# A change to a kernel

A Trainium2 kernel in Tile. Each change is traced through the code before it is run; then its result is given, and at the end why.

## The reference

~~~python
import numpy as np
import jax
import jax.numpy as jnp
def _softmax(x, axis=-1):
    return jax.nn.softmax(x, axis=axis)
def _gelu(x):
    return jax.nn.gelu(x, approximate=True)
def _silu(x):
    return jax.nn.silu(x)
def _sigmoid(x):
    return jax.nn.sigmoid(x)
def _layernorm(x, axis=-1, eps=1e-05):
    m = jnp.mean(x, axis=axis, keepdims=True)
    v = jnp.var(x, axis=axis, keepdims=True)
    return (x - m) / jnp.sqrt(v + eps)
def _scatter_add(tgt, idx, src, axis=0):
    return tgt.at[idx].add(src)
def _segment_sum(src, seg, n):
    return jax.ops.segment_sum(src, seg, n)
kernel_name = 'mk_flamingo_gated_d1_seqx_r4_6940cc'
def setup_inputs(seed: int=0):
    np.random.seed(seed)
    _w = jnp.asarray
    def _rec_inputs():
        import jax
        import jax.numpy as jnp
        _rk = jax.random.key(seed)
        x = -0.0002928 + 1 * jax.random.normal(jax.random.fold_in(_rk, 1), (64, 128, 256), jnp.float32)
        _lenS = 128 - jax.random.randint(jax.random.fold_in(_rk, 7), (64,), 0, max(1, 128 // 4) + 1, jnp.int32)
        _lenS2 = 128 - jax.random.randint(jax.random.fold_in(_rk, 8), (64,), 0, max(1, 128 // 4) + 1, jnp.int32)
        _ctx_1024P = jax.random.normal(jax.random.fold_in(_rk, 11), (64, 16, 256), jnp.float32)
        _ctx_1024c = jax.random.dirichlet(jax.random.fold_in(_rk, 511), 0.3 * jnp.ones((16,), jnp.float32), (64, 128))
        _ctx_1024t = jnp.einsum('bsk,bkd->bsd', _ctx_1024c, _ctx_1024P)
        _ctx_1024t = _ctx_1024t * jax.lax.rsqrt(jnp.mean(jnp.square(_ctx_1024t)) + 1e-12) * 0.953939
        ctx_1024 = -1.39393e-06 + 0.999914 * (_ctx_1024t + 0.3 * jax.random.normal(jax.random.fold_in(_rk, 611), (64, 128, 256), jnp.float32))
        _validS = jnp.arange(128)[None, :] < _lenS[:, None]
        _validS2 = jnp.arange(128)[None, :] < _lenS2[:, None]
        _causal = jnp.tril(jnp.ones((128, 128), dtype=bool))
        mask_BxS2_ik0 = jnp.where(jnp.broadcast_to(_validS2[:, :], (64, 128)), 0, 1).astype(jnp.int32)
        _g = jax.random.normal(jax.random.fold_in(_rk, 9001), (2, 1), jnp.float32)
        _g = jnp.sign(_g) * jnp.maximum(jnp.abs(_g), 1.0) + (_g == 0) * 1.0
        g_xattn = _g[0]
        g_ffn = _g[1]
        return (x, ctx_1024, mask_BxS2_ik0, g_xattn, g_ffn)
    x, ctx_1024, mask_BxS2_ik0, g_xattn, g_ffn = _rec_inputs()
    def _L0_xattn_setup():
        import jax, jax.numpy as jnp
        import numpy as np
        NUM_HEADS = 16
        key = jax.random.key(seed)
        ks = jax.random.split(key, 10)
        B, S, D = (2, 512, 256)
        q = jax.random.normal(ks[0], (B, S, D), dtype=jnp.float32)
        k = jax.random.normal(ks[1], (B, S, D), dtype=jnp.float32)
        v = jax.random.normal(ks[2], (B, S, D), dtype=jnp.float32)
        mask = jax.random.randint(ks[3], (B, S), 0, 2, dtype=jnp.int32)
        scale = 0.02
        Wq = jax.random.normal(ks[4], (D, D), dtype=jnp.float32) * scale
        bq = jax.random.normal(ks[5], (D,), dtype=jnp.float32) * scale
        Wk = jax.random.normal(ks[6], (D, D), dtype=jnp.float32) * scale
        bk = jax.random.normal(ks[7], (D,), dtype=jnp.float32) * scale
        Wv = jax.random.normal(ks[8], (D, D), dtype=jnp.float32) * scale
        bv = jax.random.normal(ks[9], (D,), dtype=jnp.float32) * scale
        return {'q': q, 'k': k, 'v': v, 'mask': mask, 'Wq': Wq, 'bq': bq, 'Wk': Wk, 'bk': bk, 'Wv': Wv, 'bv': bv}
    _L0_xattn_all = _L0_xattn_setup()
    _L0_xattn_in = {k: v for k, v in _L0_xattn_all.items() if k in ('Wq', 'bq', 'Wk', 'bk', 'Wv', 'bv')}
    del _L0_xattn_all
    def _L0_ffn_setup():
        import jax, jax.numpy as jnp
        import numpy as np
        B, T, C, H, E = (4, 512, 256, 512, 8)
        CAPACITY_FACTOR = 1.0
        key = jax.random.key(seed)
        ks = jax.random.split(key, 5)
        scale = 0.02
        return {'x': jax.random.normal(ks[0], (B, T, C), dtype=jnp.float32), 'Wg': jax.random.normal(ks[1], (E, C), dtype=jnp.float32) * scale, 'W1': jax.random.normal(ks[2], (E, H, C), dtype=jnp.float32) * scale, 'W2': jax.random.normal(ks[3], (E, C, H), dtype=jnp.float32) * scale, 'W3': jax.random.normal(ks[4], (E, H, C), dtype=jnp.float32) * scale}
    _L0_ffn_all = _L0_ffn_setup()
    _L0_ffn_in = {k: v for k, v in _L0_ffn_all.items() if k in ('Wg', 'W1', 'W2', 'W3')}
    del _L0_ffn_all
    return {'x': x, 'ctx_1024': ctx_1024, 'mask_BxS2_ik0': mask_BxS2_ik0, 'g_xattn': g_xattn, 'g_ffn': g_ffn, 'L0_xattn_Wq': _L0_xattn_in['Wq'], 'L0_xattn_bq': _L0_xattn_in['bq'], 'L0_xattn_Wk': _L0_xattn_in['Wk'], 'L0_xattn_bk': _L0_xattn_in['bk'], 'L0_xattn_Wv': _L0_xattn_in['Wv'], 'L0_xattn_bv': _L0_xattn_in['bv'], 'L0_ffn_Wg': _L0_ffn_in['Wg'], 'L0_ffn_W1': _L0_ffn_in['W1'], 'L0_ffn_W2': _L0_ffn_in['W2'], 'L0_ffn_W3': _L0_ffn_in['W3']}
def reference(x, ctx_1024, mask_BxS2_ik0, g_xattn, g_ffn, L0_xattn_Wq, L0_xattn_bq, L0_xattn_Wk, L0_xattn_bk, L0_xattn_Wv, L0_xattn_bv, L0_ffn_Wg, L0_ffn_W1, L0_ffn_W2, L0_ffn_W3):
    import jax
    import jax.numpy as jnp
    def _L0_xattn_ref(q, k, v, mask, Wq, bq, Wk, bk, Wv, bv):
        import jax, jax.numpy as jnp
        import numpy as np
        NUM_HEADS = 16
        B, S, D = q.shape
        H = NUM_HEADS
        dh = D // H
        Qh = (q @ Wq + bq).reshape(B, S, H, dh)
        Kh = (k @ Wk + bk).reshape(B, S, H, dh)
        Vh = (v @ Wv + bv).reshape(B, S, H, dh)
        scores = jnp.einsum('bqhd,bkhd->bhqk', Qh, Kh) / jnp.sqrt(jnp.float32(10.0))
        scores = jnp.where(mask[:, None, None, :] == 0, jnp.float32(-1000000000.0), scores)
        probs = jax.nn.softmax(scores, axis=-1)
        out = jnp.einsum('bhqk,bkhd->bqhd', probs, Vh).reshape(B, S, D)
        return out
    def _L0_ffn_ref(x, Wg, W1, W2, W3):
        import jax, jax.numpy as jnp
        import numpy as np
        B, T, C, H, E = (4, 512, 256, 512, 8)
        CAPACITY_FACTOR = 1.0
        b, t, c = x.shape
        e = Wg.shape[0]
        n = b * t
        capacity = max(1, int(CAPACITY_FACTOR * n / e))
        x_flat = x.reshape(n, c)
        scores = (x_flat @ Wg.T).T
        top_vals, token_idx = jax.lax.top_k(scores, capacity)
        token_w = jax.nn.softmax(top_vals, axis=-1)
        xg = x_flat[token_idx]
        h = jax.nn.silu(jnp.einsum('eic,ehc->eih', xg, W1)) * jnp.einsum('eic,ehc->eih', xg, W3)
        y = jnp.einsum('eih,ech->eic', h, W2) * token_w[..., None]
        out = jnp.zeros_like(x_flat).at[token_idx.reshape(-1)].add(y.reshape(-1, c))
        return out.reshape(b, t, c)
    x = x + jnp.tanh(g_xattn[0]) * _L0_xattn_ref(_layernorm(x, axis=-1), ctx_1024, ctx_1024, mask_BxS2_ik0, L0_xattn_Wq, L0_xattn_bq, L0_xattn_Wk, L0_xattn_bk, L0_xattn_Wv, L0_xattn_bv)
    x = x + jnp.tanh(g_ffn[0]) * _L0_ffn_ref(_layernorm(x, axis=-1), L0_ffn_Wg, L0_ffn_W1, L0_ffn_W2, L0_ffn_W3)
    return x
_drawn_inputs = setup_inputs
def setup_inputs(seed=0):
    import zlib
    import numpy as np
    out = dict(_drawn_inputs(seed))
    spreads = {}
    factors = {'L0_xattn_Wq': 6.76,
     'L0_xattn_bq': 8.0,
     'L0_xattn_Wk': 6.787,
     'L0_xattn_bk': 8.0,
     'L0_xattn_bv': 3.638,
     'L0_ffn_Wg': 8.0,
     'L0_ffn_W1': 8.0,
     'L0_ffn_W2': 8.0,
     'L0_ffn_W3': 8.0}
    for name, (base, spread) in spreads.items():
        noise = np.random.default_rng([zlib.crc32(name.encode()), seed]).standard_normal(out[name].shape)
        drawn = base * np.exp(spread * noise) if base else spread * noise
        out[name] = jnp.asarray(drawn.astype(out[name].dtype))
    for name, factor in factors.items():
        out[name] = (out[name] * factor).astype(out[name].dtype)
    return out
~~~

## The kernel

This version passes the check below. Parts that the changes do not touch are left out, as marked.

~~~python
import math
from contextlib import ExitStack
import concourse.bass as bass
import concourse.tile as tile
from concourse import bass_isa, mybir
from concourse._compat import with_exitstack
from concourse.masks import make_identity
# ... lines 8 to 13 stand in the diff
AX = mybir.AxisListType
PSUM = bass.MemoryType.PSUM
DRAM = bass.MemoryType.DRAM
P = 128
B, S, D = 64, 128, 256
N = B * S
H, DH = 16, 16
E, HID = 8, 512
CAP = N // E
GB = 4
NG = B // GB
GT = GB * S
ROW = D + E
EPS = 1e-5
SCALE = 1.0 / math.sqrt(10.0)
FAR = 16384.0
@with_exitstack
def gated_xattn_moe_kernel(
    ctx: ExitStack,
    tc: tile.TileContext,
    x: bass.AP,
    ctxT: bass.AP,
    mask: bass.AP,
    g_xattn: bass.AP,
    g_ffn: bass.AP,
    wq: bass.AP,
    bq: bass.AP,
    wk: bass.AP,
    bk: bass.AP,
    wv: bass.AP,
    bv: bass.AP,
    wg: bass.AP,
# ... lines 46 to 48 left out
    consts: bass.AP,
    out: bass.AP,
):
    nc = tc.nc
# ... lines 53 to 80 stand in the diff
    nc.vector.memset(ones_bf, 1.0)
    before = cp.tile([P, P], F32, name="before")
    nc.gpsimd.memset(before, 1.0)
    nc.gpsimd.affine_select(
        out=before, in_=before, compare_op=ALU.is_gt, fill=0.0, base=0,
        pattern=[[1, P]], channel_multiplier=-1,
    )
    before_bf = cp.tile([P, P], BF16, name="before_bf")
# ... lines 89 to 96 stand in the diff
        w1_sb = wp.tile([P, 2, HID], F32, name="w1_sb", tag="w1")
        w3_sb = wp.tile([P, 2, HID], F32, name="w3_sb", tag="w3")
        w2_sb = wp.tile([P, HID // P, D], F32, name="w2_sb", tag="w2")
        nc.sync.dma_start(out=w1_sb, in_=w1[e])
# ... lines 101 to 103 left out
    def split_expert(e):
        pairs = []
        for i, t in enumerate(wts.pop(e)):
            h = wp.tile(list(t.shape), F32R, name=f"wh{i}", tag=f"wh{i}")
            l = wp.tile(list(t.shape), F32R, name=f"wl{i}", tag=f"wl{i}")
            for c in range(2):
                cs = slice(c * t.shape[1] // 2, (c + 1) * t.shape[1] // 2)
                nc.scalar.copy(h[:, cs], t[:, cs])
# ... lines 112 to 306 stand in the diff
    lo = cp.tile([P, E, B], BF16, name="lo")
    hi = cp.tile([P, E, B], BF16, name="hi")
    it8 = cp.tile([P, E], BF16, name="it8")
    it128w = cp.tile([P, P, 16], BF16, name="it128w")
    tile0 = cp.tile([P, B], BF16, name="tile0")
    part = cp.tile([P, 1], F32, name="part")
    with tc.tile_pool(name="sel", bufs=1) as sl, tc.tile_pool(
        name="sel2", bufs=2
    ) as sl2, tc.tile_pool(name="ps_sel", bufs=1, space=PSUM) as ps_sel, tc.tile_pool(
        name="ps_cnt", bufs=2, space=PSUM
    ) as ps_cnt:
# ... lines 318 to 321 left out
        nc.gpsimd.iota(tile0, pattern=[[P, B]], base=0, channel_multiplier=0,
# ... lines 323 to 325 left out
        carry = sl.tile([P, E, B], F32, name="carry")
        nc.gpsimd.memset(carry, 1.0)
        nc.gpsimd.memset(carry[:, :, 0:1], 0.0)
        def wide(t):
            return t.unsqueeze(2).to_broadcast([P, E, B])
        top = sl.tile([P, E], F32, name="top")
        nc.vector.tensor_reduce(top, scores, AX.X, ALU.max)
        gtop = sl.tile([P, E], F32, name="gtop")
        nc.gpsimd.partition_all_reduce(gtop, top, P, bass_isa.ReduceOp.max)
        ex = sl.tile([P, E, B], F32, name="ex")
        nc.vector.tensor_tensor(ex, scores, wide(gtop), ALU.subtract)
        nc.scalar.activation(ex, ex, AF.Exp)
        exT = sl.tile([P, B, E], F32, name="exT")
        nc.scalar.copy(exT, ex.rearrange("p e t -> p t e"))
        nc.sync.dma_start(
            out=table[:, D:ROW].rearrange("(t p) e -> p t e", p=P), in_=exT
        )
        def reached(thr):
            cmp = sl2.tile([P, E, B], F32, name="cmp", tag="cmp")
            nc.vector.tensor_tensor(cmp, scores, wide(thr), ALU.is_ge)
            own = sl2.tile([P, E], F32, name="own", tag="own")
            nc.vector.tensor_reduce(own, cmp, AX.X, ALU.add)
# ... lines 348 to 353 left out
        thr = sl.tile([P, E], I32, name="thr")
        nc.vector.tensor_scalar(thr, cnt, CAP - 0.5, -1.0, ALU.is_lt, ALU.mult)
        for bit in range(30, -1, -1):
            cand = sl2.tile([P, E], I32, name="cand", tag="cand")
            nc.vector.tensor_scalar(cand, thr, 1 << bit, None, ALU.bitwise_xor)
            cnt = reached(cand.bitcast(F32))
            flip = sl2.tile([P, E], I32, name="flip", tag="flip")
            nc.vector.tensor_scalar(
                flip, cnt, CAP - 0.5, float(1 << bit), ALU.is_ge, ALU.mult
# ... lines 363 to 365 left out
        above = sl.tile([P, E, B], BF16, name="above")
        nc.vector.tensor_tensor(above, scores, wide(thr_f), ALU.is_gt)
        on = sl.tile([P, E, B], BF16, name="on")
        nc.vector.tensor_tensor(on, scores, wide(thr_f), ALU.is_equal)
        def ranks(sel, name):
            flat = sel.rearrange("p e t -> p (e t)")
            own = ps_sel.tile([P, E * B], F32, name=f"own_{name}")
            nc.tensor.matmul(own, before_bf, flat, start=True, stop=True)
            tot = ps_sel.tile([P, E * B], F32, name=f"tot_{name}")
            nc.tensor.matmul(tot, ones_bf, flat, start=True, stop=True)
# ... lines 376 to 420 left out
    NT = CAP // P
    HT = NT // 2
    NH = HID // P
    HW = HT * P
    with tc.tile_pool(name="idx", bufs=2) as ip, tc.tile_pool(
        name="hot", bufs=2
    ) as op, tc.tile_pool(name="rows", bufs=2 * NT) as rp, tc.tile_pool(
        name="ffn", bufs=2
    ) as fp, tc.tile_pool(name="ybuf", bufs=4) as yp, tc.tile_pool(
        name="ps_idx", bufs=1, space=PSUM
    ) as ps_idx, tc.tile_pool(name="ps_x", bufs=1, space=PSUM) as ps_x, tc.tile_pool(
        name="ps_h", bufs=2, space=PSUM
    ) as ps_h, tc.tile_pool(name="ps_y", bufs=2, space=PSUM) as ps_y:
        def gather(e):
# ... lines 435 to 447 left out
            ps = ps_idx.tile([P, 2 * NT], F32, name="ps_i", tag="idx")
# ... lines 449 to 467 left out
            rows = []
# ... lines 469 to 476 left out
        def turn(rows, half):
            mine = rows[half * HT : (half + 1) * HT]
            xh = fp.tile([P, 2, HW], F32R, name="xh", tag="xh")
            xl = fp.tile([P, 2, HW], F32R, name="xl", tag="xl")
            for c in range(2):
                ps = ps_x.tile([P, HW], F32, name="ps_xt", tag="xt")
                for t in range(HT):
                    nc.tensor.transpose(
                        ps[:, t * P : (t + 1) * P], mine[t][:, c * P : (c + 1) * P], ident
                    )
                nc.scalar.copy(xh[:, c, :], ps)
                nc.vector.tensor_tensor(xl[:, c, :], ps, xh[:, c, :].bitcast(F32), ALU.subtract)
            return xh, xl
        def up(w, x2):
# ... lines 491 to 494 left out
            for k in range(NH):
                ks = slice(k * P, (k + 1) * P)
                p1 = ps_h.tile([P, HW], F32, name="p1", tag="p1")
                p3 = ps_h.tile([P, HW], F32, name="p3", tag="p3")
                for ps, wh, wl in ((p1, w1h, w1l), (p3, w3h, w3l)):
                    n = 0
                    for a, b in ((wh, xh), (wl, xh), (wh, xl)):
                        for c in range(2):
                            nc.tensor.matmul(
                                ps, a[:, c, ks], b[:, c, :], start=(n == 0), stop=(n == 5)
# ... lines 505 to 508 left out
                hf = fp.tile([P, HW], F32, name="hf", tag="hf")
                nc.vector.tensor_tensor(hf, act, p3, ALU.mult)
                nc.scalar.copy(hh[:, k, :], hf)
                nc.vector.tensor_tensor(hl[:, k, :], hf, hh[:, k, :].bitcast(F32), ALU.subtract)
            return hh, hl
        def down(e, half, idx, rows, w, h2):
            w2h, w2l = w[2]
            hh, hl = h2
            for t in range(HT):
                n = half * HT + t
                py = ps_y.tile([P, D], F32, name="py", tag="py")
# ... lines 520 to 527 left out
                y = yp.tile([P, D], F32, name="y", tag="y")
                nc.vector.tensor_scalar(
                    y, py, rows[n][:, D + e : D + e + 1], tg_over_z[:, e : e + 1],
                    ALU.mult, ALU.mult,
                )
                nc.gpsimd.indirect_dma_start(
                    out=out,
                    out_offset=bass.IndirectOffsetOnAxis(ap=idx[:, n : n + 1], axis=0),
                    in_=y, in_offset=None, compute_op=ALU.add,
# ... lines 537 to 540 left out
        for e in range(E):
            idx, rows = ready
            for half in range(2):
                x2 = turn(rows, half)
# ... lines 545 to 549 left out
                if pend is not None:
                    down(*pend)
                pend = (e, half, idx, rows, w, h2)
            if e + 1 < E:
# ... lines 554 to 568 stand in the diff
    import concourse.bacc as bacc
    from concourse.bass_utils import run_bass_kernel_spmd
    v = {k: np.asarray(a) for k, a in inputs.items()}
    def halves(a):
        return a.reshape(*a.shape[:-2], a.shape[-2] // P, P, a.shape[-1]).swapaxes(-3, -2)
    ctx = v["ctx_1024"].reshape(NG, GB, S, 2, P).transpose(0, 4, 3, 1, 2).reshape(NG, P, 2, GT)
    given = {
        "x": v["x"].reshape(N, D),
        "ctxT": ctx,
        "mask": v["mask_BxS2_ik0"].reshape(1, N),
# ... lines 579 to 587 stand in the diff
        "w1": halves(v["L0_ffn_W1"].swapaxes(1, 2)),
        "w2": halves(v["L0_ffn_W2"].swapaxes(1, 2)),
        "w3": halves(v["L0_ffn_W3"].swapaxes(1, 2)),
        "consts": _consts(np, ml_dtypes),
# ... lines 592 to 594 left out
    for name, a in given.items():
        a = np.ascontiguousarray(a)
        arrays[f"in_{name}"] = a
        args.append(
            nc.dram_tensor(
# ... lines 600 to 602 left out
    args.append(nc.dram_tensor("out_0", (N, D), F32, kind="ExternalOutput").ap())
# ... lines 604 to 606 left out
    return np.asarray(r.results[0]["out_0"]).reshape(B, S, D)
~~~

## The check

Each version is built for the chip and then run in the instruction-level simulator with its race detector on. The run must end, and the outputs must be finite and agree with the reference within bounds. A version can fail by a data race, a semaphore race, a deadlock, NaN or inf, wrong values, a read of memory that it has not written, or a refusal by the build. The simulator fills memory that was never written with NaN and refuses most reads of bytes that still belong to an earlier tile. Tile gives a tile its slot at its first write; tiles of one tag take their slots in the order in which the code first writes them, while other ready work may be reordered; a deadlock over slots is found when the kernel is built.

## Change 1, to the kernel above

~~~diff
--- before.py
+++ after.py
@@ -8,6 +8,7 @@
 F32 = mybir.dt.float32
 F32R = mybir.dt.float32r
 BF16 = mybir.dt.bfloat16
+F16 = mybir.dt.float16
 I32 = mybir.dt.int32
 AF = mybir.ActivationFunctionType
 ALU = mybir.AluOpType
@@ -53,28 +54,9 @@
     cp = ctx.enter_context(tc.tile_pool(name="const", bufs=1))
     dram = ctx.enter_context(tc.tile_pool(name="dram", bufs=1, space=DRAM))
     table = dram.tile([N, ROW], F32, name="table")
-    cst = cp.tile([P, 3], F32, name="cst")
-    nc.sync.dma_start(out=cst, in_=consts)
-    wq_sb = cp.tile([P, 2, D], F32, name="wq_sb")
-    wk_sb = cp.tile([P, 2, D], F32, name="wk_sb")
-    wv_sb = cp.tile([P, 2, D], F32, name="wv_sb")
-    for t, src in ((wq_sb, wq), (wk_sb, wk), (wv_sb, wv)):
-        nc.scalar.dma_start(out=t, in_=src.rearrange("(c p) d -> p c d", p=P))
-    wg_sb = cp.tile([P, 2, E], F32, name="wg_sb")
-    nc.scalar.dma_start(out=wg_sb, in_=wg)
-    bq_sb = cp.tile([P, 2], F32, name="bq_sb")
-    nc.scalar.dma_start(out=bq_sb, in_=bq)
-    bk_sb = cp.tile([P, 2], F32, name="bk_sb")
-    nc.scalar.dma_start(out=bk_sb, in_=bk)
-    bv_sb = cp.tile([P, D], F32, name="bv_sb")
-    nc.scalar.dma_start(out=bv_sb, in_=bv.to_broadcast([P, D]))
-    gates = cp.tile([P, 2], F32, name="gates")
-    nc.scalar.dma_start(out=gates[:, 0:1], in_=g_xattn.to_broadcast([P, 1]))
-    nc.scalar.dma_start(out=gates[:, 1:2], in_=g_ffn.to_broadcast([P, 1]))
-    tg = cp.tile([P, 2], F32, name="tg")
-    nc.scalar.activation(tg, gates, AF.Tanh)
     ident = cp.tile([P, P], F32, name="ident")
     make_identity(nc, ident)
+    tg = cp.tile([P, 2], F32, name="tg")
     ones = cp.tile([P, P], F32, name="ones")
     nc.vector.memset(ones, 1.0)
     ones_bf = cp.tile([P, P], BF16, name="ones_bf")
@@ -89,8 +71,6 @@
     nc.vector.tensor_copy(before_bf, before)
     neg_half = cp.tile([P, GB], F32, name="neg_half")
     nc.vector.memset(neg_half, -0.5)
-    bqs = cp.tile([P, 2], F32, name="bqs")
-    nc.vector.tensor_scalar(bqs, bq_sb, SCALE, None, ALU.mult)
     scores = cp.tile([P, E, B], F32, name="scores")
     wts = {}
     def load_expert(e):
@@ -112,195 +92,437 @@
                 nc.gpsimd.tensor_tensor(l[:, cs], t[:, cs], h[:, cs].bitcast(F32), ALU.subtract)
             pairs.append((h, l))
         return pairs
-    with tc.tile_pool(name="load", bufs=3) as lp, tc.tile_pool(
-        name="proj", bufs=2
-    ) as pp, tc.tile_pool(name="small", bufs=4) as sp, tc.tile_pool(
-        name="head", bufs=3
-    ) as hp, tc.tile_pool(name="ps_sc", bufs=2, space=PSUM) as ps_sc, tc.tile_pool(
-        name="ps_pt", bufs=2, space=PSUM
-    ) as ps_pt, tc.tile_pool(name="ps_mm", bufs=2, space=PSUM) as ps_mm:
-        def layernorm(dst, src):
+    with ExitStack() as ph1:
+        def pool(name, bufs, **kw):
+            return ph1.enter_context(tc.tile_pool(name=name, bufs=bufs, **kw))
+        c1 = pool("const1", 1)
+        xp = pool("xload", 3)
+        lp = pool("load", 2)
+        ps_mm = pool("ps_mm", 2, space=PSUM)
+        ph0 = ExitStack()
+        st0 = ph0.enter_context(tc.tile_pool(name="stage", bufs=1))
+        cst = c1.tile([P, 4], F32, name="cst")
+        nc.sync.dma_start(out=cst, in_=consts)
+        gates = c1.tile([P, 2], F32, name="gates")
+        nc.sync.dma_start(out=gates[:, 0:1], in_=g_xattn.to_broadcast([P, 1]))
+        nc.sync.dma_start(out=gates[:, 1:2], in_=g_ffn.to_broadcast([P, 1]))
+        x_ld, c_ld = {}, {}
+        def load_group(g):
+            x_g = xp.tile([P, GB, D], F32, name="x_g", tag="x_g")
+            nc.sync.dma_start(
+                out=x_g, in_=x[g * GT : (g + 1) * GT, :].rearrange("(t p) d -> p t d", p=P)
+            )
+            c_g = lp.tile([P, 2, GT], F32, name="c_g", tag="c_g")
+            nc.sync.dma_start(out=c_g, in_=ctxT[g])
+            x_ld[g], c_ld[g] = x_g, c_g
+        load_group(0)
+        raw = {}
+        for nm, src in (("k", wk), ("q", wq), ("v", wv)):
+            t = st0.tile([P, 2, D], F32, name=f"w{nm}_raw")
+            nc.sync.dma_start(out=t, in_=src.rearrange("(c p) d -> p c d", p=P))
+            raw[nm] = t
+        braw = st0.tile([3, 3, D], F32, name="braw")
+        for i, src in enumerate((bq, bk, bv)):
+            nc.sync.dma_start(out=braw[:, i, :], in_=src.to_broadcast([3, D]))
+        mi = st0.tile([B, S], I32, name="mi")
+        nc.sync.dma_start(out=mi, in_=mask.rearrange("o (b s) -> (o b) s", s=S))
+        mr = st0.tile([3 * NG, GT], I32, name="mr")
+        for i in range(3):
+            nc.sync.dma_start(
+                out=mr[i * NG : (i + 1) * NG], in_=mask.rearrange("o (g k) -> (o g) k", k=GT)
+            )
+        wg_sb = c1.tile([P, 2, E], F32, name="wg_sb")
+        nc.sync.dma_start(out=wg_sb, in_=wg)
+        nc.scalar.activation(tg, gates, AF.Tanh)
+        neg_id = c1.tile([P, P], BF16, name="neg_id")
+        nc.vector.tensor_scalar(neg_id, ident, -1.0, None, ALU.mult)
+        id_bf = c1.tile([P, P], BF16, name="id_bf")
+        nc.vector.tensor_copy(id_bf, ident)
+        ones_w = c1.tile([3, GT], BF16, name="ones_w")
+        nc.vector.memset(ones_w, 1.0)
+        wq_s = c1.tile([P, 2, D], F32, name="wq_s")
+        nc.vector.tensor_scalar(
+            wq_s.rearrange("p c (d h) -> p c d h", h=H),
+            raw["q"].rearrange("p c (h d) -> p c d h", h=H), SCALE, None, ALU.mult,
+        )
+        wk_f = st0.tile([P, 2, D], F32, name="wk_f")
+        nc.vector.tensor_copy(
+            wk_f.rearrange("p c (d h) -> p c d h", h=H),
+            raw["k"].rearrange("p c (h d) -> p c d h", h=H),
+        )
+        wv_f = st0.tile([P, 2, D], F32, name="wv_f")
+        nc.vector.tensor_scalar(wv_f, raw["v"], tg[:, 0:1], None, ALU.mult)
+        def two(t, nm):
+            h = c1.tile([P, 2, D], F32R, name=f"{nm}_h")
+            l = c1.tile([P, 2, D], F32R, name=f"{nm}_l")
+            nc.vector.tensor_copy(h, t)
+            nc.vector.tensor_tensor(l, t, h.bitcast(F32), ALU.subtract)
+            return h, l
+        wk_2 = two(wk_f, "wk")
+        wv_2 = two(wv_f, "wv")
+        bf = st0.tile([3, 3, D], F32, name="bf")
+        for i in range(2):
+            src = braw[:, i, :].rearrange("p (h d) -> p d h", h=H)
+            dst = bf[:, i, :].rearrange("p (d h) -> p d h", h=H)
+            nc.vector.tensor_scalar(dst, src, SCALE if i == 0 else 1.0, None, ALU.mult)
+        nc.vector.tensor_scalar(bf[:, 2, :], braw[:, 2, :], tg[0:3, 0:1], None, ALU.mult)
+        b_parts = c1.tile([3, 3, D], BF16, name="b_parts")
+        bp = [st0.tile([3, 3, D], BF16, name=f"bp{i}") for i in range(3)]
+        rest = st0.tile([3, 3, D], F32, name="rest")
+        nc.vector.tensor_copy(bp[0], bf)
+        nc.vector.tensor_tensor(rest, bf, bp[0], ALU.subtract)
+        nc.vector.tensor_copy(bp[1], rest)
+        nc.vector.tensor_tensor(bp[2], rest, bp[1], ALU.subtract)
+        nc.vector.tensor_scalar(b_parts, bp[0], cst[0:3, 1:2], None, ALU.mult)
+        for i in (1, 2):
+            pick = st0.tile([3, 3, D], BF16, name=f"pick{i}")
+            nc.vector.tensor_scalar(pick, bp[i], cst[0:3, 1 + i : 2 + i], None, ALU.mult)
+            nc.vector.tensor_tensor(b_parts, b_parts, pick, ALU.add)
+        mf = st0.tile([B, S], F32, name="mf")
+        nc.vector.tensor_scalar(mf, mi, 0.0, None, ALU.not_equal)
+        some = st0.tile([B, 1], F32, name="some")
+        nc.vector.tensor_reduce(some, mf, AX.X, ALU.max)
+        some_w = st0.tile([B, P], F32, name="some_w")
+        nc.vector.tensor_copy(some_w, some.to_broadcast([B, P]))
+        live_ps = ps_mm.tile([P, GT], F32, name="live_ps", tag="mm")
+        nc.tensor.matmul(live_ps[:, :B], some_w, ident[:B, :B], start=True, stop=True)
+        live = c1.tile([P, B], F32, name="live")
+        nc.vector.tensor_copy(live, live_ps[:, :B])
+        live_bf = c1.tile([3, B], BF16, name="live_bf")
+        nc.vector.tensor_copy(live_bf, live[0:3, :])
+        mb = st0.tile([3 * NG, GT], BF16, name="mb")
+        nc.vector.tensor_scalar(mb, mr, 0.0, cst[: 3 * NG, 0:1], ALU.is_equal, ALU.mult)
+        mb_d = dram.tile([3, N], BF16, name="mb_d")
+        nc.sync.dma_start(out=mb_d.rearrange("t (g k) -> (t g) k", k=GT), in_=mb)
+        ph0.close()
+        kp = pool("stack", 1)
+        qp1 = pool("parts", 1)
+        ap1 = pool("projA", 1)
+        vp = pool("vals", 3)
+        pp = pool("post", 2)
+        sp = pool("small", 4)
+        hp = pool("head", 3)
+        ps_s = pool("ps_s", 2, space=PSUM)
+        ps_t = pool("ps_t", 2, space=PSUM)
+        ps_o = pool("ps_o", 2, space=PSUM)
+        HT2 = 2 * P
+        NR, MR, XR = 96, 99, 102
+        NST = 4
+        qst = [kp.tile([P, H, HT2], BF16, name=f"qst{i}") for i in range(NST)]
+        kst = [kp.tile([P, H, HT2], BF16, name=f"kst{i}") for i in range(NST)]
+        for t in (x for pair in zip(qst, kst) for x in pair):
+            nc.gpsimd.memset(t[NR:], 1.0)
+        def layernorm(dst, src, keep=None):
             st = sp.tile([P, GB, 6], F32, name="st", tag="st")
             mv = sp.tile([P, GB, 2], F32, name="mv", tag="mv")
             for j in range(GB):
                 nc.vector.bn_stats(st[:, j, :], src[:, j, :])
                 nc.vector.bn_aggr(mv[:, j, :], st[:, j, :])
+            nm = sp.tile([P, GB], F32, name="nm", tag="nm")
+            nc.gpsimd.tensor_scalar(nm, mv[:, :, 0], -1.0, None, ALU.mult)
             ve = sp.tile([P, GB], F32, name="ve", tag="ve")
-            nc.vector.tensor_scalar(ve, mv[:, :, 1], EPS, None, ALU.add)
+            nc.gpsimd.tensor_scalar(ve, mv[:, :, 1], EPS, None, ALU.add)
             rstd = sp.tile([P, GB], F32, name="rstd", tag="rstd")
             nc.gpsimd.tensor_tensor(rstd, ve, neg_half, ALU.pow)
+            if keep is not None:
+                nc.gpsimd.tensor_tensor(rstd, rstd, keep, ALU.mult)
             for j in range(GB):
-                nc.vector.tensor_scalar(
-                    dst[:, j, :], src[:, j, :], mv[:, j, 0:1], rstd[:, j : j + 1],
-                    ALU.subtract, ALU.mult,
-                )
-        def transpose_rows(dst, src):
-            for c in range(2):
-                ps = ps_mm.tile([P, GT], F32, name="ps_t", tag="mm")
-                for j in range(GB):
-                    nc.tensor.transpose(
-                        ps[:, j * P : (j + 1) * P], src[:, j, c * P : (c + 1) * P], ident
-                    )
-                if c == 0:
-                    nc.scalar.copy(dst[:, c, :], ps)
-                else:
-                    nc.vector.tensor_copy(dst[:, c, :], ps)
-        def load_group(g):
-            x_g = lp.tile([P, GB, D], F32, name="x_g", tag="x_g")
-            nc.sync.dma_start(
-                out=x_g, in_=x[g * GT : (g + 1) * GT, :].rearrange("(t p) d -> p t d", p=P)
-            )
-            c_g = lp.tile([P, 2, GT], F32, name="c_g", tag="c_g")
-            nc.sync.dma_start(out=c_g, in_=ctxT[g])
-            m_g = lp.tile([P, GT], I32, name="m_g", tag="m_g")
-            nc.sync.dma_start(
-                out=m_g, in_=mask[:, g * GT : (g + 1) * GT].to_broadcast([P, GT])
-            )
-            return x_g, c_g, m_g
-        def project(x_g, c_g, m_g):
-            keep = pp.tile([P, 2, GT], F32, name="keep", tag="keep")
-            for par in range(2):
-                nc.vector.tensor_scalar(
-                    keep[:, par, :], m_g, 0.0, cst[:, par : par + 1], ALU.not_equal, ALU.mult
-                )
-            mb = pp.tile([P, GT], BF16, name="mb", tag="mb")
-            nc.vector.tensor_scalar(mb, m_g, 0.0, cst[:, 2:3], ALU.is_equal, ALU.mult)
-            xn = pp.tile([P, GB, D], F32, name="xn", tag="xn")
-            layernorm(xn, x_g)
-            xnT = pp.tile([P, 2, GT], F32, name="xnT", tag="xnT")
-            transpose_rows(xnT, xn)
-            qT = pp.tile([P, 2, GT], F32, name="qT", tag="qT")
-            kT = pp.tile([P, 2, 2, GT], F32, name="kT", tag="kT")
-            for c in range(2):
-                pk = ps_mm.tile([P, GT], F32, name="pk", tag="mm")
+                nc.gpsimd.tensor_scalar(
+                    dst[:, j, :], src[:, j, :], nm[:, j : j + 1], rstd[:, j : j + 1],
+                    ALU.add, ALU.mult,
+                )
+        def transpose_rows(dst, src, c):
+            ps = ps_mm.tile([P, GT], F32, name="ps_tr", tag="mm")
+            for j in range(GB):
+                nc.tensor.transpose(
+                    ps[:, j * P : (j + 1) * P], src[:, j, c * P : (c + 1) * P], ident
+                )
+            nc.scalar.copy(dst[:, c, :], ps)
+        def three(ps, outs):
+            for t in range(3):
+                nc.scalar.copy(outs[t], ps)
+                if t < 2:
+                    nc.tensor.matmul(
+                        ps, neg_id, outs[t], start=False, stop=True, skip_group_check=True
+                    )
+        vals, halves_q, halves_k, x1s = {}, {}, {}, {}
+        def stage_a(g):
+            box = {}
+            def norm():
+                if g + 1 < NG:
+                    load_group(g + 1)
+                xn = ap1.tile([P, GB, D], F32, name="xn", tag="xn")
+                layernorm(xn, x_ld[g], live[:, g * GB : (g + 1) * GB])
+                box["xn"] = xn
+                ch = ap1.tile([P, 2, GT], F32R, name="ch", tag="ch")
+                cl = ap1.tile([P, 2, GT], F32R, name="cl", tag="cl")
+                c_g = c_ld.pop(g)
+                for c in range(2):
+                    nc.vector.tensor_copy(ch[:, c], c_g[:, c])
+                    nc.gpsimd.tensor_tensor(
+                        cl[:, c], c_g[:, c], ch[:, c].bitcast(F32), ALU.subtract
+                    )
+                box["c"] = ch, cl
+                box["xnT"] = ap1.tile([P, 2, GT], F32, name="xnT", tag="xnT")
+                box["q"] = qp1.tile([P, 3, 2, GT], BF16, name="q_parts", tag="q_parts")
+                box["k"] = qp1.tile([P, 3, 2, GT], BF16, name="k_parts", tag="k_parts")
+                box["qd"] = dram.tile([3, DH, H, GT], BF16, name=f"qd{g}")
+                box["kd"] = dram.tile([3, DH, H, GT], BF16, name=f"kd{g}")
+                va = vp.tile([P, GB, H, 50], BF16, name="va", tag="va")
+                nc.gpsimd.memset(va[:, :, :, 48:49], 1.0)
+                vals[g] = va
+            def turn(c):
+                transpose_rows(box["xnT"], box["xn"], c)
+            def query(c):
+                ps = ps_mm.tile([P, GT], F32, name="pq", tag="mm")
+                cs = slice(c * P, (c + 1) * P)
+                nc.tensor.matmul(
+                    ps, b_parts[:, 0, cs],
+                    live_bf[:, g * GB : (g + 1) * GB].unsqueeze(2).to_broadcast([3, GB, P]),
+                    start=True, stop=False,
+                )
                 for cc in range(2):
                     nc.tensor.matmul(
-                        pk, wk_sb[:, cc, c * P : (c + 1) * P], c_g[:, cc, :],
-                        start=(cc == 0), stop=(cc == 1),
-                    )
-                for par in range(2):
-                    nc.vector.scalar_tensor_tensor(
-                        kT[:, c, par, :], pk, bk_sb[:, c : c + 1], keep[:, par, :],
-                        ALU.add, ALU.mult,
-                    )
-            for c in range(2):
-                pq = ps_mm.tile([P, GT], F32, name="pq", tag="mm")
-                for cc in range(2):
+                        ps, wq_s[:, cc, cs], box["xnT"][:, cc, :], start=False, stop=(cc == 1)
+                    )
+                three(ps, [box["q"][:, t, c, :] for t in range(3)])
+            def key(c):
+                ps = ps_mm.tile([P, GT], F32, name="pk", tag="mm")
+                cs = slice(c * P, (c + 1) * P)
+                ch, cl = box["c"]
+                nc.tensor.matmul(ps, b_parts[:, 1, cs], ones_w, start=True, stop=False)
+                n = 0
+                for w, a in ((wk_2[0], ch), (wk_2[1], ch), (wk_2[0], cl)):
+                    for cc in range(2):
+                        nc.tensor.matmul(
+                            ps, w[:, cc, cs], a[:, cc, :], start=False, stop=(n == 5)
+                        )
+                        n += 1
+                three(ps, [box["k"][:, t, c, :] for t in range(3)])
+            def value(jj):
+                ps = ps_mm.tile([P, 2, D], F32, name="pv", tag="mm")
+                ch, cl = box["c"]
+                for i in range(2):
+                    tok = slice((2 * jj + i) * P, (2 * jj + i + 1) * P)
                     nc.tensor.matmul(
-                        pq, wq_sb[:, cc, c * P : (c + 1) * P], xnT[:, cc, :],
-                        start=(cc == 0), stop=(cc == 1),
-                    )
-                nc.scalar.activation(
-                    qT[:, c, :], pq, AF.Identity, bias=bqs[:, c : c + 1], scale=SCALE
-                )
-            return qT, kT, mb
-        def attend(j, x_g, c_g, qT, kT, mb, x1_g):
-            tok = slice(j * P, (j + 1) * P)
-            pv_ps = ps_mm.tile([P, GT], F32, name="pv", tag="mm")
-            for cc in range(2):
-                nc.tensor.matmul(
-                    pv_ps[:, :D], c_g[:, cc, tok], wv_sb[:, cc, :],
-                    start=(cc == 0), stop=(cc == 1),
-                )
-            va = hp.tile([P, H, DH + 1], F32, name="va", tag="va")
-            nc.gpsimd.memset(va[:, :, DH : DH + 1], 1.0)
-            nc.vector.tensor_tensor(
-                va[:, :, :DH],
-                pv_ps[:, :D].rearrange("p (h d) -> p h d", d=DH),
-                bv_sb.rearrange("p (h d) -> p h d", d=DH),
-                ALU.add,
+                        ps[:, i], ones_w[:, :P], b_parts[:, 2, :], start=True, stop=False
+                    )
+                    n = 0
+                    for a, w in ((ch, wv_2[0]), (cl, wv_2[0]), (ch, wv_2[1])):
+                        for cc in range(2):
+                            nc.tensor.matmul(
+                                ps[:, i], a[:, cc, tok], w[:, cc, :], start=False, stop=(n == 5)
+                            )
+                            n += 1
+                va = vals[g]
+                v4 = ps.rearrange("p j (h d) -> p j h d", d=DH)
+                for t in range(3):
+                    out_t = va[:, 2 * jj : 2 * jj + 2, :, t * DH : (t + 1) * DH]
+                    nc.scalar.copy(out_t, v4)
+                    if t < 2:
+                        for i in range(2):
+                            nc.tensor.matmul(
+                                v4[:, i], neg_id, out_t[:, i], start=False, stop=True,
+                                skip_group_check=True,
+                            )
+            def put(nm):
+                for t in range(3):
+                    nc.sync.dma_start(
+                        out=box[nm + "d"][t].rearrange("(c d) h k -> (d h) c k", c=2),
+                        in_=box[nm][:, t],
+                    )
+            return [
+                norm, lambda: key(0), lambda: key(1), lambda: put("k"),
+                lambda: turn(0), lambda: turn(1), lambda: query(0), lambda: query(1),
+                lambda: put("q"), lambda: value(0), lambda: value(1),
+            ], box
+        def stacks(hf, box):
+            g = hf // 2
+            tok = slice((hf % 2) * HT2, (hf % 2 + 1) * HT2)
+            q, k = qst[hf % NST], kst[hf % NST]
+            r = 0
+            for n in (3, 2, 1):
+                nc.sync.dma_start(
+                    out=k[r : r + DH * n], in_=box["kd"][0:n, :, :, tok],
+                )
+                nc.sync.dma_start(
+                    out=q[r : r + DH * n],
+                    in_=box["qd"][3 - n, :, :, tok].unsqueeze(0).to_broadcast([n, DH, H, HT2]),
+                )
+                r += DH * n
+            nc.sync.dma_start(
+                out=k[NR:MR],
+                in_=mb_d[:, hf * HT2 : (hf + 1) * HT2].unsqueeze(1).to_broadcast([3, H, HT2]),
             )
-            po = None
-            for pair in range(2):
-                sc = ps_sc.tile([P, 2, 4, P], F32, name="sc", tag="sc")
-                for ii in range(2):
-                    i = 2 * pair + ii
-                    r = slice(32 * i, 32 * i + 32)
+            halves_q[hf], halves_k[hf] = q, k
+        mx_of = {}
+        def stage_s(b):
+            hf, i2 = b // 2, b % 2
+            tok = slice(i2 * P, (i2 + 1) * P)
+            def bank(i):
+                if i2 == 0 and i == 0:
+                    mx_of[hf] = sp.tile([P, 2, H], F32, name="mx", tag="mx")
+                q, k = halves_q[hf], halves_k[hf]
+                sc = ps_s.tile([P, 4, P], F32, name="sc", tag="sc")
+                for m in range(4):
+                    h = 4 * i + m
                     nc.tensor.matmul(
-                        sc[:, ii],
-                        ones_bf[r, :],
-                        mb[r, tok].unsqueeze(1).to_broadcast([32, 4, P]),
-                        start=True, stop=False,
-                    )
-                for c in range(2):
-                    for ii in range(2):
-                        i = 2 * pair + ii
-                        r = slice(32 * i, 32 * i + 32)
+                        sc[:, m, :], q[:MR, h, tok], k[:MR, h, tok], start=True, stop=True
+                    )
+                nc.vector.tensor_reduce(
+                    mx_of[hf][:, i2, 4 * i : 4 * i + 4], sc, AX.X, ALU.max
+                )
+            def finish():
+                mx = mx_of.pop(hf)
+                nm = sp.tile([P, 2, 3, H], BF16, name="nmx", tag="nmx")
+                neg = sp.tile([P, 2, H], F32, name="neg", tag="neg")
+                nc.gpsimd.tensor_scalar(neg, mx, -1.0, None, ALU.mult)
+                nc.gpsimd.tensor_scalar(nm[:, :, 0, :], mx, -1.0, None, ALU.mult)
+                nc.gpsimd.tensor_tensor(neg, neg, nm[:, :, 0, :], ALU.subtract)
+                nc.gpsimd.tensor_scalar(nm[:, :, 1, :], neg, 1.0, None, ALU.mult)
+                nc.gpsimd.tensor_tensor(nm[:, :, 2, :], neg, nm[:, :, 1, :], ALU.subtract)
+                mt = ps_mm.tile([3 * H, 2, P], BF16, name="mt", tag="mm")
+                for i in range(2):
+                    nc.tensor.transpose(
+                        mt[:, i, :], nm[:, i].rearrange("p t h -> p (t h)"), id_bf
+                    )
+                ms = sp.tile([3 * H, 2, P], BF16, name="ms", tag="ms")
+                nc.scalar.copy(ms, mt)
+                nc.sync.dma_start(out=halves_q[hf][MR:XR], in_=ms)
+            ps = [lambda i=i: bank(i) for i in range(4)]
+            if i2 == 1:
+                ps.append(finish)
+            return ps
+        def stage_p(b):
+            g, j = b // GB, b % GB
+            hf, i2 = b // 2, b % 2
+            tok = slice(i2 * P, (i2 + 1) * P)
+            box = {}
+            def score(i):
+                if i == 0 and j == 0:
+                    x1s[g] = pp.tile([P, GB, D], F32, name="x1_g", tag="x1_g")
+                q, k = halves_q[hf], halves_k[hf]
+                st = ps_t.tile([P, 4, P], F32, name="sct", tag="sct")
+                for m in range(4):
+                    h = 4 * i + m
+                    nc.tensor.matmul(
+                        st[:, m, :], k[:XR, h, tok], q[:XR, h, tok], start=True, stop=True
+                    )
+                pf = hp.tile([P, 4, P], F32, name="pf", tag="pf")
+                nc.scalar.activation(pf, st, AF.Exp)
+                phi = hp.tile([P, 4, P], F16, name="phi", tag="phi")
+                nc.scalar.activation(phi, st, AF.Exp)
+                plo = hp.tile([P, 4, P], F16, name="plo", tag="plo")
+                eng = nc.gpsimd if i % 2 else nc.vector
+                eng.tensor_tensor(plo, pf, phi, ALU.subtract)
+                box[i] = phi, plo
+            def weigh(i):
+                if i % 2 == 0:
+                    box["po"] = ps_o.tile([P, 8, 50], F32, name="po", tag="po")
+                if i == 0:
+                    box["at"] = hp.tile([P, H, DH], F32, name="at", tag="at")
+                po = box["po"]
+                phi, plo = box.pop(i)
+                for m in range(4):
+                    h = 4 * i + m
+                    o = po[:, h % 8, 0:49]
+                    v = vals[g][:, j, h, 0:49]
+                    nc.tensor.matmul(o, phi[:, m, :], v, start=True, stop=False)
+                    nc.tensor.matmul(o, plo[:, m, :], v, start=False, stop=True)
+                if i % 2 == 1:
+                    hs = slice(4 * i - 4, 4 * i + 4)
+                    rden = sp.tile([P, 8], F32, name="rden", tag="rden")
+                    nc.vector.reciprocal(rden, po[:, :, 48])
+                    rs = sp.tile([P, 8, DH], F32, name="rs", tag="rs")
+                    nc.vector.tensor_reduce(
+                        rs, po[:, :, 0:48].rearrange("p h (t d) -> p h d t", t=3), AX.X, ALU.add
+                    )
+                    nc.vector.tensor_tensor(
+                        box["at"][:, hs, :], rs,
+                        rden.unsqueeze(2).to_broadcast([P, 8, DH]), ALU.mult,
+                    )
+                if i == 3:
+                    nc.gpsimd.tensor_tensor(
+                        x1s[g][:, j, :], box["at"].rearrange("p h d -> p (h d)"),
+                        x_ld[g][:, j, :], ALU.add,
+                    )
+            return score, weigh
+        def stage_r(g):
+            box = {}
+            def norm():
+                x_ld.pop(g)
+                x1_g = x1s.pop(g)
+                rows = slice(g * GT, (g + 1) * GT)
+                nc.sync.dma_start(
+                    out=out[rows, :].rearrange("(t p) d -> p t d", p=P), in_=x1_g
+                )
+                xn2 = pp.tile([P, GB, D], F32, name="xn2", tag="xn2")
+                layernorm(xn2, x1_g)
+                nc.sync.dma_start(
+                    out=table[rows, 0:D].rearrange("(t p) d -> p t d", p=P), in_=xn2
+                )
+                box["xn2"] = xn2
+                box["xn2T"] = pp.tile([P, 2, GT], F32, name="xn2T", tag="xn2T")
+            def route():
+                xn2T = box["xn2T"]
+                ps = ps_mm.tile([P, GT], F32, name="ps_rt", tag="mm")
+                for j in range(GB):
+                    for cc in range(2):
                         nc.tensor.matmul(
-                            sc[:, ii, 2 * c : 2 * c + 2, :], qT[r, c, tok], kT[r, c, :, tok],
-                            start=False, stop=(c == 1),
+                            ps[:, j * E : (j + 1) * E],
+                            xn2T[:, cc, j * P : (j + 1) * P], wg_sb[:, cc, :],
+                            start=(cc == 0), stop=(cc == 1),
                         )
-                scf = sc.rearrange("p i m k -> p (i m) k")
-                top = sp.tile([P, 8], F32, name="top", tag="top")
-                nc.vector.tensor_reduce(top, scf, AX.X, ALU.max)
-                pr = hp.tile([P, 8, P], F32, name="pr", tag="pr")
-                nc.vector.tensor_tensor(
-                    pr, scf, top.unsqueeze(2).to_broadcast([P, 8, P]), ALU.subtract
-                )
-                nc.scalar.activation(pr, pr, AF.Exp)
-                if po is None:
-                    po = ps_mm.tile([P, GT], F32, name="po", tag="mm")
-                for ii in range(2):
-                    i = 2 * pair + ii
-                    pt = ps_pt.tile([P, 4, P], F32, name="pt", tag="pt")
-                    for m in range(4):
-                        nc.tensor.transpose(pt[:, m, :], pr[:, 4 * ii + m, :], ident)
-                    ptS = hp.tile([P, 4, P], F32, name="ptS", tag="ptS")
-                    nc.scalar.copy(ptS, pt)
-                    for m in range(4):
-                        h = 8 * (m // 2) + 2 * i + m % 2
-                        nc.tensor.matmul(
-                            po[:, h * (DH + 1) : (h + 1) * (DH + 1)],
-                            ptS[:, m, :], va[:, h, :],
-                            start=True, stop=True,
-                        )
-            pov = po[:, : H * (DH + 1)].rearrange("p (h d) -> p h d", d=DH + 1)
-            rden = sp.tile([P, H], F32, name="rden", tag="rden")
-            nc.vector.reciprocal(rden, pov[:, :, DH])
-            nc.vector.tensor_scalar(rden, rden, tg[:, 0:1], None, ALU.mult)
-            x1v = x1_g[:, j, :].rearrange("p (h d) -> p h d", d=DH)
-            nc.vector.tensor_tensor(
-                x1v, pov[:, :, :DH], rden.unsqueeze(2).to_broadcast([P, H, DH]), ALU.mult
-            )
-            nc.vector.tensor_tensor(x1_g[:, j, :], x1_g[:, j, :], x_g[:, j, :], ALU.add)
-        def route(g, x1_g):
-            rows = slice(g * GT, (g + 1) * GT)
-            nc.sync.dma_start(
-                out=out[rows, :].rearrange("(t p) d -> p t d", p=P), in_=x1_g
-            )
-            xn2 = pp.tile([P, GB, D], F32, name="xn2", tag="xn2")
-            layernorm(xn2, x1_g)
-            nc.sync.dma_start(
-                out=table[rows, 0:D].rearrange("(t p) d -> p t d", p=P), in_=xn2
-            )
-            xn2T = pp.tile([P, 2, GT], F32, name="xn2T", tag="xn2T")
-            transpose_rows(xn2T, xn2)
-            ps = ps_mm.tile([P, GT], F32, name="ps_s", tag="mm")
-            for j in range(GB):
-                for cc in range(2):
-                    nc.tensor.matmul(
-                        ps[:, j * E : (j + 1) * E],
-                        xn2T[:, cc, j * P : (j + 1) * P], wg_sb[:, cc, :],
-                        start=(cc == 0), stop=(cc == 1),
-                    )
-            nc.vector.tensor_copy(
-                scores[:, :, g * GB : (g + 1) * GB],
-                ps[:, : GB * E].rearrange("p (t e) -> p e t", e=E),
-            )
-        loaded = {0: load_group(0)}
-        pending = None
-        for g in range(NG):
-            if g + 1 < NG:
-                loaded[g + 1] = load_group(g + 1)
-            x_g, c_g, m_g = loaded.pop(g)
-            qT, kT, mb = project(x_g, c_g, m_g)
-            x1_g = lp.tile([P, GB, D], F32, name="x1_g", tag="x1_g")
-            for j in range(GB):
-                attend(j, x_g, c_g, qT, kT, mb, x1_g)
-                if j == 0 and pending is not None:
-                    route(*pending)
-            pending = (g, x1_g)
-        route(*pending)
+                nc.vector.tensor_copy(
+                    scores[:, :, g * GB : (g + 1) * GB],
+                    ps[:, : GB * E].rearrange("p (t e) -> p e t", e=E),
+                )
+            return [
+                norm, lambda: transpose_rows(box["xn2T"], box["xn2"], 0),
+                lambda: transpose_rows(box["xn2T"], box["xn2"], 1), route,
+            ]
+        AHEAD_A, AHEAD_S = 9, 3
+        a_queue, box_of = [], {}
+        late = None
+        r_queue = []
+        for b in range(-AHEAD_A, B + 6):
+            ab = b + AHEAD_A
+            if ab % GB == 0 and ab // GB < NG:
+                pieces, bx = stage_a(ab // GB)
+                box_of[ab // GB] = bx
+                a_queue += pieces
+            todo = []
+            sb = b + AHEAD_S
+            need = b + AHEAD_S + 2
+            pre = []
+            if need % 2 == 0 and 0 <= need < B:
+                pre.append(lambda hf=need // 2: stacks(hf, box_of[hf // 2]))
+            s_pieces = stage_s(sb) if 0 <= sb < B else []
+            p_now = stage_p(b) if 0 <= b < B else None
+            if b >= GB and b % GB == 0 and b // GB - 1 < NG:
+                r_queue += stage_r(b // GB - 1)
+            na = -(-len(a_queue) // (GB - ab % GB))
+            a_now, a_queue = a_queue[:na], a_queue[na:]
+            r_now, r_queue = r_queue[:1], r_queue[1:]
+            fill = a_now + r_now
+            for f in pre:
+                f()
+            for i in range(4):
+                if p_now:
+                    p_now[0](i)
+                if s_pieces:
+                    s_pieces.pop(0)()
+                if late is not None:
+                    late()
+                    late = None
+                n = -(-len(fill) // (4 - i))
+                for f in fill[:n]:
+                    f()
+                fill = fill[n:]
+                if p_now:
+                    late = lambda w=p_now[1], i=i: w(i)
+            for f in s_pieces:
+                f()
     wp = ctx.enter_context(tc.tile_pool(name="ffn_w", bufs=2))
     load_expert(0)
     tg_over_z = cp.tile([P, E], F32, name="tg_over_z")
@@ -554,15 +776,14 @@
                 w = wn
         down(*pend)
 def _consts(np, ml_dtypes):
-    p = np.arange(P)
-    even = (p // DH) % 2 == 0
     a = np.float32(-1e9).astype(ml_dtypes.bfloat16).astype(np.float32)
     b = np.float32(-1e9 - float(a)).astype(ml_dtypes.bfloat16).astype(np.float32)
     c = np.float32(-1e9 - float(a) - float(b))
     assert float(c) == float(c.astype(ml_dtypes.bfloat16))
-    parts = np.zeros(32, np.float32)
-    parts[:3] = a, b, c
-    return np.stack([even, ~even, np.tile(parts, 4)], axis=1).astype(np.float32)
+    out = np.zeros((P, 4), np.float32)
+    out[: 3 * NG, 0] = np.repeat([a, b, c], NG)
+    out[:3, 1:4] = np.eye(3)
+    return out
 def kernel(**inputs):
     import ml_dtypes
     import numpy as np
@@ -579,9 +800,9 @@
         "g_xattn": v["g_xattn"].reshape(1, 1),
         "g_ffn": v["g_ffn"].reshape(1, 1),
         "wq": v["L0_xattn_Wq"],
-        "bq": v["L0_xattn_bq"].reshape(2, P).T,
+        "bq": v["L0_xattn_bq"].reshape(1, D),
         "wk": v["L0_xattn_Wk"],
-        "bk": v["L0_xattn_bk"].reshape(2, P).T,
+        "bk": v["L0_xattn_bk"].reshape(1, D),
         "wv": v["L0_xattn_Wv"],
         "bv": v["L0_xattn_bv"].reshape(1, D),
         "wg": halves(v["L0_ffn_Wg"].T),
~~~

### Trace

**Step 1. Hunks in order.**
- F16 is added as a dtype. The early weight and bias loads leave `cp`; `tg` stays there, and `bqs` goes.
- A new `ph1` stack holds pools `c1`, `xp`, `lp`, `ps_mm`, and a temporary `stage` pool that `ph0.close()` ends.
- Weights are permuted and split into F32R pairs; biases become three bf16 parts in `b_parts`; the mask parts go to DRAM `mb_d`.
- `qst`/`kst` (four each) hold stacked bf16 parts: 96 product rows, 3 mask rows, 3 max rows.
- `three` and `value` peel bf16 parts off PSUM with `neg_id` matmuls at `start=False`.
- `stage_s` finds the maxima; `stage_p` recomputes the scores transposed, exponentiates and weighs; `stage_r` routes.
- A new loop over `b` from -9 to 69 drives everything. `_consts` and the bias shapes change to match.

**Step 2. Constants and setup.** `_consts` returns [128, 4]: rows 0–15 of column 0 hold a, 16–31 hold b, 32–47 hold c. `mr` stacks three mask copies at 16-row steps, so `mb` row (t, g) carries part t, and `mb_d` viewed `(t g) k` agrees. Columns 1–3 are the 3×3 identity that picks part i for row i of `b_parts`. `some_w` [64, 128] against `ident[:64, :64]` gives `live[p, b] = some[b]`. A fully masked batch gets a zero query, so its scores are the bare mask value, which matches the reference.

**Step 3. Head permutation.** `wq_s` and `wk_f` place column `h*16+d` at `d*16+h`. Projection half c then has partition `(d%8)*16+h`, and `put` writes it through `"(c d) h k -> (d h) c k"`. `kd` and `qd` therefore hold [part, d, h, token].

**Step 4. Stacks.** For n=3, rows 0–47 hold key parts 0, 1, 2 against query part 0. For n=2, rows 48–79 hold key parts 0, 1 against query part 1. For n=1, rows 80–95 pair key part 0 with query part 2. Rows 96–98 have ones in q (memset from partition 96) and mask parts in k. Rows 99–101 have ones in k and negated max parts in q. `ms` [48, 2, 128] flattens to (t, h, token), the same element order as q[99:102]. Does the first score matmul read unwritten rows? No: it stops at `:MR`.

**Step 5. Space.** In bytes per partition: printed `cp` tiles 10,528; `c1` 13,824; `xp` 12,288; `lp` 8,192; `kp` 65,536; `qp1` 12,288; `ap1` 16,384; `vp` 19,200; `pp` 24,576; `hp` 15,360; `sp` 6,912. That is 205,088 against about 212,800, a margin of about 7,700. PSUM pools are 2+2+2+2 banks, exactly eight. `po` is 8·50·4 = 1,600 bytes and stays inside one bank.

**Step 6. Schedule and slots.** At b=-9, `ab`=0 and stage_a(0) queues 11 pieces. Three run at once, then three, three and two, so the query `put` is emitted at b=-7. `stacks(0)` comes at b=-5, `stage_s(0)` at b=-3 and `stage_p(0)` at b=0. In the middle, `x_g` for group g+3 reuses group g's slot, whose last read is `weigh(3)` of block 4g+3, emitted as `late` in the next trip. That read needs nothing of group g+3, so no cycle appears. At b=64 `late` runs before the `r_now` piece, so `x_ld.pop(15)` follows its last use. Routing of group 15 ends at b=67, before the loop ends at 69.

**Step 7. `three` on queries and keys.** Does `start=False` after a finished group still add? Each `ps` is one bank with a single opening: the bias matmul with `start=True` over all 512 columns. Nothing else opens a group in that bank before the `neg_id` matmuls, so the bits are set and the subtraction accumulates. The Trainium skill's PSUM page says that ending a group has no observable effect on the bits. This use is sound.

**Step 8. `value`, the same idea with two groups.** `ps = ps_mm.tile([P, 2, D], F32, ...)` occupies 2·256·4 = 2,048 bytes, exactly one bank.
- For i=0, `ps[:, 0]` opens with `start=True`, takes six more matmuls, and columns 0–255 hold V with bits set.
- For i=1, `ps[:, 1]` opens with `start=True` over all 128 partitions. The PSUM page states that such a matmul clears written-bits over the whole 2 KiB bank in the quadrants it writes, leaving data alone. Columns 0–255 keep V, but their bits are now clear; only columns 256–511 have bits set.

Could the residual loop still be right? At t=0, `nc.scalar.copy(out_t, v4)` reads correct data for both halves. Then `nc.tensor.matmul(v4[:, i], neg_id, out_t[:, i], start=False, ...)` runs. For i=1 it adds and leaves V - hi. For i=0 the bits are clear, so it overwrites: columns 0–255 become -hi and their bits are set.

At t=1 the i=0 part copied is -hi, exactly representable in bf16. The next matmul now adds: -hi + hi = 0. At t=2 the part is 0. The three parts for i=0 sum to hi - hi + 0 = 0.

**Step 9. Consequence.** `rs` in `weigh` sums the three 16-wide parts. For token blocks j=0 and j=2 of every group all values are zero up to rounding, whereas `rden` stays right because column 48 is a memset one. Half the 64 batches lose their attention term, so `x1` is about x there. V has a spread of roughly 0.3 and the gate's tanh is at least 0.76, so the miss is large; the changed rows also alter layernorm, routing scores and the top-CAP choice. All values stay finite. `skip_group_check=True` is passed on those matmuls, so a group check does not stand in the way.

**Step 10. Remaining places.** In `weigh`, eight heads share one bank, each with `start=True` then `start=False` back to back. A later head's clear meets only finished heads that nothing accumulates onto again, so that pattern holds. `route` follows the same order per block. `mt` is bf16 from bf16, as a transpose requires, with 128-wide even runs.

**Step 11. Weighing.** The bit clearing in `value` is certain on every schedule, because these matmuls all write one bank of one tile, `ps`, and so keep their order in the tensor queue. The DMAs with differently grouped shapes and the f16-by-bf16 matmuls carry a small build risk that the printed lines do not settle. The forecast is a complete run with finite outputs that disagree with the reference.

Verdict before the run: it gives wrong values (chance of passing: 4 in 100).

### Result

The version gave wrong values.

~~~text
output 0 (64, 128, 256): relative error 1.652e-01 (under 2e-2 is asked for); farthest at (0, 2, 43): -19.94912338256836 for -8.388254165649414
~~~

## Trying a fix

Step 8 found this: in `value`, the second `start=True` clears the bits of `ps[:, 0]`. The farthest miss, (0, 2, 43), -19.949 for -8.388, lies in batch 0, block j=0, one of those halves. One opening must cover the whole bank before either half accumulates.

~~~diff
--- before.py
+++ after.py
@@ -303,14 +303,17 @@
                 ps = ps_mm.tile([P, 2, D], F32, name="pv", tag="mm")
                 ch, cl = box["c"]
+                nc.tensor.matmul(
+                    ps, ones_w[:, :P],
+                    b_parts[:, 2, :].unsqueeze(1).to_broadcast([3, 2, D]),
+                    start=True, stop=False,
+                )
                 for i in range(2):
                     tok = slice((2 * jj + i) * P, (2 * jj + i + 1) * P)
-                    nc.tensor.matmul(
-                        ps[:, i], ones_w[:, :P], b_parts[:, 2, :], start=True, stop=False
-                    )
                     n = 0
                     for a, w in ((ch, wv_2[0]), (cl, wv_2[0]), (ch, wv_2[1])):
                         for cc in range(2):
                             nc.tensor.matmul(
-                                ps[:, i], a[:, cc, tok], w[:, cc, :], start=False, stop=(n == 5)
+                                ps[:, i], a[:, cc, tok], w[:, cc, :],
+                                start=False, stop=(i == 1 and n == 5),
                             )
                             n += 1
~~~

The bias matmul writes all 512 columns and sets their bits, so both halves accumulate and both residual subtractions add. One stop closes the group after the last product. The earlier kernel opened a bank with the same kind of broadcast operand and then accumulated into slices of it. Space and slots are unchanged. The remaining risk is a second numerical fault, for instance a shifted top-CAP choice, hidden so far by the large miss. Chance of passing: 88 in 100.

The patched version passed the check.

The pass confirms that the two openings in one bank caused the wrong values; the patched version was not run on a chip. The patch cures the fault: the openings become one, and all residual subtractions of the change stay. It gives up nothing of the change and adds no wait between engines. The two edits were tested together, so the single `stop` is not shown to be needed on its own. The sentence that one opening must cover the whole bank is stricter than the rule: an opening on `ps[:, 0]` alone already clears the bits of the whole bank in its quadrants, and the first `start=False` write into `ps[:, 1]` then overwrites and sets its bits. So keeping `start=True` for `i == 0` alone, together with the patch's single `stop`, is another place to mend, untested here.

## Why change 1 failed

The deciding rule is on the Trainium skill's PSUM page: a matmul that opens a group clears written-bits, not data, over the whole 2 KiB bank in the quadrants it writes. Before the change `pv_ps[:, :D]` held one group and nothing accumulated onto it after it was read. A chip would be harmed too: the page gives the rule as measured on trn2, with wrong numbers and no error.

The trace in hindsight. Step 8 decided it, by the real cause, and its arithmetic recounts correctly. The eight banks of step 5 and the schedule counts of step 6 hold as well.

Step 1 is false in "Weights are permuted and split into F32R pairs": of the three attention weights, `wk` alone has both. `wq_s` is permuted but stays one F32 tile, and `wv_f` is split without permutation. Step 1 also puts the `stage` pool on `ph1`; the code enters it on a separate stack, `st0 = ph0.enter_context(...)`, which is why `ph0.close()` ends it.

The pass of the patched version, which keeps those lines, settles for the build and the simulator the doubt of step 11 (grouped DMA shapes, `phi` times `va`) and the no-cycle claim of step 6. Step 10's `po` pattern also stands there.

To carry over. When a `start=False` matmul is meant to add onto PSUM columns, whether their group has finished or is still open, check whether a `start=True` matmul elsewhere in the same bank and quadrants comes between the last write of those columns and the addition. It clears their written-bits, and the addition becomes an overwrite.
